# A change to a kernel

A Trainium2 kernel in raw Bass. Each change is traced through the code before it is run; then its result is given, and at the end why.

## The inputs

The reference program's inputs, by name, type and shape:

~~~text
L0_attn_x: float32 [32, 256, 128]
L0_attn_w_qkv: float32 [384, 128]
L0_attn_b_qkv: float32 [384]
L0_attn_w1_write: float32 [64, 128]
L0_attn_w2_write: float32 [64, 128]
L0_attn_w1_read: float32 [64, 128]
L0_attn_w2_read: float32 [64, 128]
L0_attn_w_out: float32 [128, 128]
L0_attn_b_out: float32 [128]
L0_attn_decay_logits: float32 [16]
L0_attn_bias_scale: float32 [16]
L0_ffn_Wg: float32 [128, 8]
L0_ffn_W1: float32 [8, 128, 256]
L0_ffn_W2: float32 [8, 128, 256]
L0_ffn_W3: float32 [8, 256, 128]
L0_c: float32 [32, 128]
L0_wmod: float32 [128, 768]
~~~

## The kernel

This version passes the check below. Parts that the changes do not touch are left out, as marked.

~~~python
import concourse.bass as bass
from concourse import mybir
from contextlib import ExitStack
fp32 = mybir.dt.float32
f32r = mybir.dt.float32r
bf16 = mybir.dt.bfloat16
i32 = mybir.dt.int32
u32 = mybir.dt.uint32
ALU = mybir.AluOpType
ACT = mybir.ActivationFunctionType
AX = mybir.AxisListType
P = 128
NB, T, D = 32, 256, 128
H, DH, PD = 16, 8, 4
NT = T // P
E, HF = 8, 256
NS, NR = 6, 6
# ... lines 18 to 25 left out
DIMS = NS * DH
LINES = NS * NR
PEAK0 = DIMS + LINES
TOP = PEAK0 + 3
MR = P // 2
INC = MR + LINES
LW = T + P
# ... lines 33 to 37 left out
        self.sem, self.per = sem, per
def wait(eng, signal, batch, k=None):
# ... lines 40 to 44 left out
JOBS = [
# ... lines 46 to 48 left out
    (3, 0, "attnT", -1, 1), (3, 1, "kq", 3, 0),
# ... lines 50 to 59 left out
def span(start, count):
    return slice(start, start + count) if isinstance(start, int) else bass.ds(start, count)
def one(batch):
    return span(batch, 1)
def live(batch):
    return not isinstance(batch, int) or 0 <= batch < NB
FILL = {(-3, 0, 1): [("norm", 0)], (-3, 1, 0): [("lines", 0)], (-3, 3, 1): [("kq", 0), ("v", 0)], (-3, 4, 1): [("norm", 1)],
        (-3, 7, 2): [("lineT", 0)],
        (-2, 0, 1): [("lines", 1)], (-2, 3, 1): [("kq", 1), ("v", 1)], (-2, 4, 1): [("norm", 2)], (-2, 7, 2): [("lineT", 1)],
        (-1, 0, 1): [("lines", 2)], (-1, 3, 1): [("kq", 2)], (-1, 4, 1): [("norm", 3)], (-1, 6, 1): [("max0", 0)],
# ... lines 70 to 85 left out
def build(nc, x, w_qkv, b_qkv, w1_write, w2_write, w1_read, w2_read, w_out, b_out,
          decay_logits, bias_scale, Wg, W1, W2, W3, c, wmod, out):
    with ExitStack() as whole:
# ... lines 89 to 109 left out
        QF = [queries[:, n] for n in range(2)]
# ... lines 111 to 117 left out
        dim_rows = [nc.dram_tensor(f"dim_rows{n}", (2, DIMS, H, T), bf16).ap() for n in range(3)]
        line_rows = [nc.dram_tensor(f"line_rows{n}", (2, LINES, H, LW), bf16).ap() for n in range(3)]
# ... lines 120 to 141 left out
        KT = [a(f"KT{n}", [P, H, T], bf16) for n in range(2)]
        KI = a("KI", [P, H, T], bf16)
        QI = a("QI", [P, H, T], bf16)
        VP = [a(f"VP{n}", [P, NT, H, 32]) for n in range(2)]
# ... lines 146 to 152 left out
def setup(nc, stack, sem, sb, v):
    x, mod, ident = v["x"], v["mod"], v["ident"]
    w_proj, decay = v["w_proj"], v["decay"]
    with stack:
# ... lines 157 to 190 left out
        with nc.Block() as block:
            @block.sync
            def _(sp):
                sp.dma_start(wq_raw[:], v["w_qkv"].rearrange("(m p) d -> p m d", p=P)).then_inc(ld_w, 16)
                for n, w in enumerate(("w1_write", "w1_read", "w2_write", "w2_read")):
                    sp.dma_start(wl_raw[:, n, :], v[w]).then_inc(ld_w, 16)
                for half in range(2):
                    for u in range(2):
                        c0 = half * 64 + u * 32
                        sp.dma_start(wo_raw[:, c0:c0 + 32].rearrange("o (j m) -> o j m", j=2),
                                     v["w_out"][:, half * 64:half * 64 + 64].rearrange("o (j u m) -> o u j m", u=2, j=2)[:, u])\
                          .then_inc(ld_w, 16)
                for n in range(8):
                    k = NB * NT // 8
                    sp.dma_start(v["x_all"][:, n * k * D:(n + 1) * k * D].rearrange("p (n d) -> p n d", d=D), xd[:, n * k:(n + 1) * k, :]).then_inc(ld_x, 16)
                sp.wait_ge(ld_x, 128)
            @block.gpsimd
            def _(pool):
# ... lines 209 to 257 left out
                for m in range(2):
                    step(nc.gpsimd.memset(v["KT"][m][64:96].rearrange("p h t -> p (h t)").bitcast(u32), ones_pair))
                    step(nc.gpsimd.memset(pairs(v["KT"][m])[0:PEAK0, :, P // 2:P], 0))
# ... lines 261 to 315 left out
            def _(dve):
# ... lines 317 to 321 left out
                for m in range(2):
                    nc.vector.memset(pairs(v["QF"][m])[0:PEAK0, :, 0:P // 2], 0)
# ... lines 324 to 375 left out
def attend(nc, whole, stack, sb, sem, signal, v):
    x_all, mod, ident = v["x_all"], v["mod"], v["ident"]
    run, onesb, trib, xg = v["run"], v["onesb"], v["trib"], v["xg"]
    dim_rows, line_rows = v["dim_rows"], v["line_rows"]
# ... lines 380 to 382 left out
    with stack.enter_context(ExitStack()):
        a = lambda name, shape, dt=fp32: sb(stack, name, shape, dt)
        KT, QF, KI, QI, VP = v["KT"], v["QF"], v["KI"], v["QI"], v["VP"]
# ... lines 386 to 412 left out
        PT = [a(f"PT{n}", [P, 6 * P]) for n in range(4)]
# ... lines 414 to 454 left out
        rows_loaded = [signal(f"rows_loaded{n}", 64) for n in range(2)]
        lines_loaded = [signal(f"lines_loaded{n}", 32) for n in range(2)]
        pre_ready, maxed = signal("pre_ready", 8), signal("maxed", 8)
# ... lines 458 to 461 left out
        sc_ready, exped, pv_ready = (signal(n, 8) for n in ("sc_ready", "exped", "pv_ready"))
# ... lines 463 to 480 left out
            .rearrange("p k (t x) -> p k t x", t=NT)[:, :, :, 0:2 * triple]
        def diagonal(bank_pair, n):
            return bank_pair[:, n, :].rearrange("p (t k) -> p t k", t=2)[:, :, 0:P]
        def seeded(p):
            return sc[:, 1024 * (p % 2):1024 * (p % 2) + 512].rearrange("p (n t k) -> p n t k", n=2, t=NT)
        def across(p):
            return sc[:, 512 + 256 * (p % 2):768 + 256 * (p % 2)].rearrange("p (n k) -> p n k", n=2)
        def from_first(weights, p, n):
            blocks = weights[:].rearrange("p (g k) -> p g k", g=6)
            return blocks[:, 2 * n:5 + n:4 - n, :] if p % 2 == 0 else blocks[:, n:3 + 2 * n:2 + n, :]
        def from_second(weights, p, n):
            blocks = weights[:].rearrange("p (g k) -> p g k", g=6)
            return blocks[:, 2 * n + 1, :] if p % 2 == 0 else blocks[:, 3 + 2 * n, :]
        def outer_products(eng, ops, jb):
            wait(eng, used["lines"], jb)
            wait(eng, crossed, jb - 1)
            settle(eng, outer_settled)
            for n in range(2):
                p1 = lines[:, n].rearrange("p t (i h) -> p t i h", h=H)
                p2 = lines[:, 2 + n].rearrange("p t (j h) -> p t j h", h=H)
                for t in range(NT):
                    last = ops.tensor_tensor(
                        outer[:, NT * n + t].rearrange("p (i j) h -> p i j h", i=PD),
                        p1[:, t].unsqueeze(2).broadcast_to([P, PD, PD, H]), p2[:, t].unsqueeze(1).broadcast_to([P, PD, PD, H]),
                        ALU.mult)
            last.then_inc(outered.sem, 1)
        def crosses(eng, ops, jb):
            wait(eng, outered, jb)
            wait(eng, squares, jb - 1)
            wait(eng, line_turn, jb - 1)
            by_kind = outer[:].rearrange("p (k t) f h -> p k t f h", k=2)
            ops.tensor_tensor(cross_first, by_kind[:, :, :, 1:4, :], by_kind[:, :, :, 4:13:4, :], ALU.subtract)
            for r, (f0, f1) in enumerate(((11, 14), (13, 7), (6, 9))):
                last = ops.tensor_tensor(cross_last[:, :, :, r, :], by_kind[:, :, :, f0, :], by_kind[:, :, :, f1, :], ALU.subtract)
            last.then_inc(crossed.sem, 1)
        def line_values(eng, ops, jb):
            wait(eng, root_squared, jb)
            a0, a1 = newton
            ops.tensor_tensor(a1[:], a0[:], norm_half[:], ALU.mult).then_inc(newton_step.sem, 1)
            wait(eng, newton_step, jb, 1)
            ops.tensor_tensor(a0[:], a1[:], three_halves[:].unsqueeze(2).broadcast_to([P, KT2, H]), ALU.add)\
              .then_inc(newton_step.sem, 1)
            wait(eng, newton_step, jb, 2)
            ops.tensor_tensor(a1[:], a0[:], root[:], ALU.mult).then_inc(newton_step.sem, 1)
            wait(eng, newton_step, jb, 3)
            ops.tensor_tensor(a0[:], a1[:], v["line_scale"][:], ALU.mult).then_inc(newton_step.sem, 1)
            wait(eng, newton_step, jb, 4)
            wait(eng, ready["lineT"], jb - 1)
            ops.tensor_tensor(line_tok[:].rearrange("p (k t) r h -> p k t r h", k=2),
                                    cross_all.rearrange("p k t (r h) -> p k t r h", h=H),
                                    a0[:].rearrange("p (k t) h -> p k t h", k=2).unsqueeze(3).broadcast_to([P, 2, NT, 6, H]), ALU.mult)\
              .then_inc(line_turn.sem, 1)
        def pad(eng, kind, group):
            _, rows = nc.values_load_multi_w_load_instructions(
                pad_at[0:1, group[0]:group[-1] + 1], engines=[kind], min_val=0, max_val=E * CAP - P,
                skip_runtime_bounds_check_because="the rows are worked out from counts on the chip and bounded there")
            for e, row in zip(group, rows):
                eng.dma_start(xg[span(row, P), :], pads[:, e, :]).then_inc(padded, 16)
        with nc.Block() as block:
            @block.sync
            def _(sp):
                def hold(signal, batch, k=None):
                    wait(sp, signal, batch, k)
                    settle(sp, sp_settled)
                def slots(rows):
                    return rows.rearrange("(s r) h t -> (r h) s t", s=NS)
                def spread(dst, parts, kq, done):
                    for s0, count, part in COMP_K if kq == 0 else COMP_Q:
                        src = parts[:, part:part + 1].broadcast_to([parts.shape[0], count, parts.shape[2]]) if kq == 0 else parts[:, 0:count]
                        sp.dma_start(dst[:, s0:s0 + count], src).then_inc(done, 16)
                def store_dims(jb):
                    for half in range(2):
                        hold(rows_loaded[half], jb - 3)
                    hold(dim_low, jb)
                    for kq in range(2):
                        spread(slots(dim_rows[jb % 3][kq]), dim_part[:, :, kq], kq, dims_stored.sem)
                def store_lines(jb):
                    for half in range(2):
                        hold(rows_loaded[half], jb - 3)
                        hold(lines_loaded[half], jb - 3)
# ... lines 561 to 576 stand in the diff
                    heads, done = slice(8 * half, 8 * half + 8), lines_loaded[half].sem
                    for kq, tile in ((0, KI), (1, QI)):
                        sp.dma_start(tile[MR:INC, heads, :], line_rows[jb % 3][kq, :, heads, 0:T]).then_inc(done, 16)
                def load_peaks(jb, par, half):
# ... lines 581 to 598 stand in the diff
                for n, w in enumerate(("W1", "W2")):
                    sp.dma_start(w_raw[:, :, n, :], v[w].rearrange("e p h -> p e h")).then_inc(v["w_loaded"], 16)
                sp.dma_start(v["w3"][:], v["W3"].rearrange("e (m p) d -> p e m d", p=P)).then_inc(v["w_loaded"], 16)
                sp.wait_ge(v["mod_stored"], 16)
                sp.wait_ge(init, 1)
                iterations(sp, body)
                sp.dma_start(xg[E * CAP:XROWS, :].rearrange("(n p) d -> p n d", p=P), pads[:, 8:16, :]).then_inc(padded, 16)
                sp.wait_ge(pads_known, 1)
                pad(sp, mybir.EngineType.SP, range(0, 4))
                sp.wait_ge(padded, 16 * (E + 1))
            @block.tensor
            def _(pe):
                def incidences(b, p):
                    if p % 4 == 0:
                        wait(pe, lines_loaded[p // 4], b)
                    wait(pe, exped, b, p - 1)
                    for n in range(2):
                        h = 2 * p + n
                        for t in range(NT):
                            blk = slice(t * P, (t + 1) * P)
                            last = nc.tensor.matmul(seeded(p)[:, n, t, :], KI[0:INC, h, blk], QI[0:INC, h, blk],
                                                    start=n == 0 and t == 0, stop=True, skip_group_check=True)
                    last.then_inc(inc_ready.sem, 1)
                def scores(b, par, p):
                    wait(pe, weighed, b, p + 1)
                    wait(pe, exped, b, p)
                    if p % 4 == 0:
                        wait(pe, peak_loaded[p // 4], b)
                    for n in range(2):
                        h = 2 * p + n
                        first, second = slice(0, P), slice(P, T)
                        nc.tensor.matmul(seeded(p)[:, n, 0, :], KT[par][0:TOP, h, first], QF[par][0:TOP, h, first], start=False, stop=True,
                                         skip_group_check=True)
                        nc.tensor.matmul(across(p)[:, n, :], KT[par][0:TOP, h, first], QF[par][0:TOP, h, second], start=True, stop=True)
                        last = nc.tensor.matmul(seeded(p)[:, n, 1, :], KT[par][0:TOP, h, second], QF[par][0:TOP, h, second],
                                                start=False, stop=True, skip_group_check=True)
                    last.then_inc(sc_ready.sem, 1)
                def prescores(b, par, p):
                    if p % 4 == 0:
                        wait(pe, rows_loaded[p // 4], b)
                    wait(pe, maxed, b, p)
                    for n in range(2):
                        h = 2 * p + n
                        nc.tensor.matmul(pre[:, n, 0:P], QF[par][0:DIMS + LINES, h, 0:P], KT[par][0:DIMS + LINES, h, 0:P], start=True, stop=False)
                        nc.tensor.matmul(pre[:, n, P:3 * P], QF[par][0:DIMS + LINES, h, P:T], KT[par][0:DIMS + LINES, h, :], start=False, stop=False)
                        last = nc.tensor.matmul(diagonal(pre, n), identb[:], causal[:].unsqueeze(1).broadcast_to([P, 2, P]),
                                                start=False, stop=True)
                    last.then_inc(pre_ready.sem, 1)
                def values_out(b, par, p):
                    if p == 0:
                        wait(pe, used["v"], b)
                    if p % 4 == 0:
                        wait(pe, head_out, b, p // 4)
                    wait(pe, exped, b, p + 3)
                    quad = p % 2
                    heads = [(32 * k, 2 * (p + 2 * (k // 2)) + k % 2, k % 2, PT[(p + 2 * (k // 2)) % 4]) for k in range(4)]
                    for row, h, n, weights in heads:
                        nc.tensor.matmul(pv[row:row + 32, quad, :].rearrange("p (g q) -> p g q", g=2), VP[par][:, 0, h, :],
                                         from_first(weights, p, n), start=True, stop=False)
                    for row, h, n, weights in heads:
                        last = nc.tensor.matmul(pv[row:row + 32, quad, P:T] if quad == 0 else pv[row:row + 32, quad, 0:P],
                                                VP[par][:, 1, h, :], from_second(weights, p, n), start=False, stop=True)
                    last.then_inc(pv_ready.sem, 2)
                def job(name, jb):
                    par = jb % 2
                    if (was := before(name, jb)) is not None:
                        wait(pe, used[was[0]], was[1])
                    B = bank[BANK[name]]
                    if name == "norm":
                        wait(pe, normed, jb)
                        for t in range(NT):
                            last = nc.tensor.transpose(B[:, t * P:(t + 1) * P], xhat[:, t, :], ident[:])
                    elif name == "kq":
                        wait(pe, used["norm"], jb)
                        for n in range(2):
                            last = nc.tensor.matmul(B[:, n * T:(n + 1) * T], w_proj[:, n * D:(n + 1) * D], hT[par][:, 1:T + 1],
                                                    start=True, stop=True)
                    elif name == "lines":
                        wait(pe, used["norm"], jb)
                        for t in range(NT):
# ... lines 679 to 713 left out
                    elif name == "res":
                        wait(pe, used["out"], jb)
                        for t in range(NT):
                            blk = slice(t * P, (t + 1) * P)
# ... lines 718 to 773 left out
            def _(dve):
                def body(b, par):
                    for p in range(8):
# ... lines 777 to 789 left out
                        if live(pb):
                            half, i = pp // 4, 2 * (pp % 4)
                            wait(dve, pre_ready, pb, pp + 1)
# ... lines 793 to 956 left out
            def _(act):
                def evacuate(name, jb, par):
                    B = bank[BANK[name]]
                    wait(act, ready[name], jb)
                    done = used[name].sem
                    if name == "norm":
                        wait(act, ready["v"], jb - 2)
                        nc.scalar.activation(hT[par][:, 1:T + 1], B[:, 0:T], ACT.Identity, bias=mod[:, 0, one(jb)],
                                             scale=mod[:, 1, one(jb)]).then_inc(done, 1)
                    elif name == "kq":
# ... lines 967 to 970 left out
                        last.then_inc(done, 1)
                    elif name == "lineT":
                        wait(act, line_low, jb - 1)
                        nc.scalar.activation(line_val[:].rearrange("p (n k) -> p n k", n=2)[:, :, 0:T],
                                             B[0:6 * H, :].rearrange("p (n k) -> p n k", n=2), ACT.Copy).then_inc(done, 1)
                    elif name == "lines":
                        wait(act, outered, jb - 1)
                        nc.scalar.activation(lines[:], B[:, :].rearrange("p (t s i) -> p s t i", t=NT, s=4), ACT.Copy).then_inc(done, 1)
                    elif name == "v":
                        wait(act, pv_ready, jb - 2)
                        nc.scalar.activation(VP[par][:, :, :, 0:DH], B[:, 0:T].rearrange("p (t h d) -> p t h d", t=NT, d=DH),
                                             ACT.Copy).then_inc(done, 1)
                    elif name[:-1] == "max":
                        half = int(name[-1])
                        wait(act, peak_loaded[half], jb - 1)
                        nc.scalar.activation(peakT[half][:], B[0:24, 0:T], ACT.Copy, scale=-1.0).then_inc(done, 1)
                    elif name == "attnT":
                        nc.scalar.activation(attnT[:], B[:, 0:T], ACT.Copy).then_inc(done, 1)
                    elif name == "out":
                        wait(act, ready["res"], jb - 1)
                        nc.scalar.activation(yT[:], B[:, 0:T], ACT.Identity, bias=v["gate_bias"][:, one(jb)],
                                             scale=mod[:, 2, one(jb)]).then_inc(done, 1)
                    elif name == "norm2":
                        wait(act, ready["back"], jb - 1)
                        nc.scalar.activation(h2T[:], B[:, 0:T], ACT.Identity, bias=mod[:, 3, one(jb)],
                                             scale=mod[:, 4, one(jb)]).then_inc(done, 1)
                    elif name == "back":
                        wait(act, scattered, jb - 2)
                        nc.scalar.activation(stage[par][:, :, :, 0:D], B[:, 0:T].rearrange("p (t d) -> p t d", t=NT).unsqueeze(2)
                                             .broadcast_to([P, NT, 2, D]), ACT.Copy).then_inc(done, 1)
# ... lines 1001 to 1005 left out
                def exponentials(b, p):
                    wait(act, sc_ready, b, p + 1)
                    wait(act, pv_ready, b, (-2, 0, 0, 0, 2, 4, 4, 4)[p])
                    window = slice(6 * P * (p % 2), 6 * P * (p % 2) + 6 * P)
# ... lines 1010 to 1015 left out
                def body(b, par):
                    for p in range(8):
# ... lines 1018 to 1046 left out
                        if p == 3 and live(b + 3):
                            wait(act, used["kq"], b + 3)
# ... lines 1049 to 1075 left out
                def weights_first(e):
                    if e == 0:
                        act.wait_ge(v["w_loaded"], 16 * 3)
                        wait(act, sc_ready, NB - 1)
                        wait(act, pre_ready, NB - 1)
                    nc.scalar.activation(w_hi[:, e, :], w_lo[:, e, :].bitcast(fp32), ACT.Copy).then_inc(w_high, 1)
                def normalise(jb, rs, nb, xhat, read, done):
# ... lines 1083 to 1087 left out
                    last.then_inc(done.sem, 1)
# ... lines 1089 to 1094 left out
            def _(pool):
# ... lines 1096 to 1150 left out
                def inverse_std(jb, var, mv, ve, nm, stepped, rs, done, nb, shift, last_read):
# ... lines 1152 to 1157 left out
                    nc.gpsimd.tensor_tensor(rs[:], ve[:], v["neg_half"][:], ALU.pow).then_inc(done.sem, 1)
                    wait(pool, done, jb)
# ... lines 1160 to 1204 left out
def experts(nc, whole, sb, sem, signal, v):
# ... lines 1206 to 1209 left out
    with whole.enter_context(ExitStack()) as stack:
# ... lines 1211 to 1250 left out
        def quarter(c):
            return c // 4, slice(4 * (c % 4), 4 * (c % 4) + 4)
        def eighth(o):
            return slice(o % 2 * QN // 2, (o % 2 + 1) * QN // 2)
# ... lines 1255 to 1258 left out
        with nc.Block() as block:
            @block.sync
            def _(sp):
                def body(i, count):
                    for r in range(count):
                        row, = known(mybir.EngineType.SP, row_i, one(tile_at(i, r)), XROWS - P)
                        if not (isinstance(i, int) and i == 0):
                            wait(sp, y_sent[r % 8], i - 1, 16 * (r // 8 + 1))
                        sp.dma_start(xt[r][:], xg[span(row, P), :]).then_inc(x_loaded[r].sem, 16)
                tiles(sp, body)
                for n in range(8):
                    sp.wait_ge(y_sent[n].sem, 16 * (TILES // 8))
                for o in range(8):
                    sp.dma_start(ya[o // 2][:, eighth(o)], yab_rows[0, :, o * QN // 2:(o + 1) * QN // 2]).then_inc(y_loaded[o], 16)
                for c in range(16):
                    q, n = quarter(c)
                    wait(sp, summed_odd if c % 2 else summed, c // 2)
                    sp.dma_start(outd[:, 2 * c:2 * c + 2], ya[q][:, n].rearrange("p (b t) d -> p b t d", t=NT)).then_inc(stored, 16)
                sp.wait_ge(stored, 16 * 16)
# ... lines 1278 to 1444 left out
~~~

## The check

Each version is built for the chip and then run in the instruction-level simulator with its race detector on. The run must end, and the outputs must be finite and agree with the reference within bounds. A version can fail by a data race, a semaphore race, a deadlock, NaN or inf, wrong values, a read of memory that it has not written, or a refusal by the build. The simulator fills memory that was never written with NaN and refuses most reads of bytes that still belong to an earlier tile. The race detector takes semaphore waits and drains, with what follows from them, as order. Queue order serves between TensorE's matmuls and transposes, except in the row-tile case below; on another engine it does not order a compute instruction's write after an earlier compute instruction's read, whatever the distance. It also counts as data races, when nothing orders them, two engines on one PSUM bank and 32-partition quadrant, reads included; two matmuls from different row tiles of one tiling mode into one bank and quadrant; and two Pool instructions in which different Q7 cores both read or both write the same 16 partitions, the cores being counted from each operand's start partition. A wait on an engine's compute instruction covers its earlier compute instructions. Most reads of SBUF or PSUM bytes last written under another tensor's name are refused, padding included.

## Change 1, to the kernel above

~~~diff
--- before.py
+++ after.py
@@ -561,16 +561,19 @@
                     hold(line_low, jb)
                     for kq in range(2):
                         spread(slots(line_rows[jb % 3][kq]), line_part[:, :, kq * LW:(kq + 1) * LW], kq, lines_stored.sem)
-                def load_rows(jb, par, half):
+                def load_dims(jb, par, half):
                     hold(dims_stored, jb)
+                    hold(sc_ready, jb - 2, 4 * half + 4)
+                    heads = slice(8 * half, 8 * half + 8)
+                    for kq, tile in ((0, KT[par]), (1, QF[par])):
+                        sp.dma_start(tile[0:DIMS, heads, :], dim_rows[jb % 3][kq, :, heads, :]).then_inc(rows_loaded[half].sem, 16)
+                def load_decayed(jb, par, half):
                     hold(lines_stored, jb)
                     hold(sc_ready, jb - 2, 4 * half + 4)
-                    hold(pre_ready, jb - 1, 4 * half + 1)
-                    heads, done = slice(8 * half, 8 * half + 8), rows_loaded[half].sem
+                    heads = slice(8 * half, 8 * half + 8)
                     for kq, tile in ((0, KT[par]), (1, QF[par])):
-                        sp.dma_start(tile[0:DIMS, heads, :], dim_rows[jb % 3][kq, :, heads, :]).then_inc(done, 16)
-                        sp.dma_start(tile[DIMS:DIMS + LINES, heads, kq * P:kq * P + P],
-                                     line_rows[jb % 3][kq, :, heads, T:LW]).then_inc(done, 16)
+                        sp.dma_start(tile[DIMS:PEAK0, heads, kq * P:kq * P + P], line_rows[jb % 3][kq, :, heads, T:LW])\
+                          .then_inc(rows_loaded[half].sem, 16)
                 def load_lines(jb, half):
                     hold(lines_stored, jb)
                     hold(inc_ready, jb - 1, 4 * half + 4)
@@ -581,18 +584,22 @@
                     hold(used[f"max{half}"], jb)
                     sp.dma_start(QF[par][PEAK0:TOP, 8 * half:8 * half + 8, :], peakT[half][:]).then_inc(peak_loaded[half].sem, 16)
                 def body(b, par):
+                    if live(b + 1):
+                        load_dims(b + 1, 1 - par, 1)
+                        load_decayed(b + 1, 1 - par, 1)
                     if live(b):
                         load_peaks(b, par, 1)
                     if live(b + 1):
-                        load_rows(b + 1, 1 - par, 1)
                         load_lines(b + 1, 0)
                     if live(b + 2):
                         store_lines(b + 2)
+                        load_dims(b + 2, par, 0)
                     if live(b + 1):
                         load_peaks(b + 1, 1 - par, 0)
+                    if live(b + 2):
+                        load_decayed(b + 2, par, 0)
+                    if live(b + 1):
                         load_lines(b + 1, 1)
-                    if live(b + 2):
-                        load_rows(b + 2, par, 0)
                     if live(b + 3):
                         store_dims(b + 3)
                 w_raw = v["w_lo"][:].bitcast(fp32).rearrange("p e (n h) -> p e n h", n=2)
~~~

### Trace

1. The hunks, in order.
   - Hunk 1 splits `load_rows` into `load_dims` (rows 0 to 48 of `KT[par]` and `QF[par]`, from `dim_rows`) and `load_decayed` (rows 48 to 84, from `line_rows`). Both increment `rows_loaded[half]`. `hold(pre_ready, jb - 1, 4 * half + 1)` disappears. `load_dims` holds `dims_stored` and `sc_ready`; `load_decayed` holds `lines_stored` and `sc_ready`.
   - Hunk 2 reorders the SP `body`. Half 1 of batch b+1 moves ahead of `load_peaks(b, par, 1)`. `load_dims(b + 2, par, 0)` moves ahead of `load_peaks(b + 1, 1 - par, 0)`. `load_decayed(b + 2, par, 0)` moves ahead of `load_lines(b + 1, 1)`.

2. Shapes. DIMS = 6*8 = 48, LINES = 36, PEAK0 = 84, so `DIMS:PEAK0` is the old `DIMS:DIMS + LINES`. `load_dims` issues two DMAs and `load_decayed` two, 16 each: 64 per batch and half. That matches `signal(f"rows_loaded{n}", 64)`. All four are plain SP copies between DRAM and SBUF, with no new operand form. Closed.

3. Do the loads overwrite rows still being read? `KT[par]` and `QF[par]` were last used by batch jb-2. Both halves hold `sc_ready, jb - 2, 4 * half + 4`, so scores p = 3 (or 7) of that batch have finished. Those scores waited on `peak_loaded[half]`, which follows `used["max0"]` or `used["max1"]`, and thus that half's prescores. The two functions write disjoint partition rows. Closed by the retained `sc_ready` hold.

4. Is DRAM staging written before it is read, and kept until it is read? `load_dims(b+2)` follows `store_dims(b+2)` from body b-1 and holds `dims_stored`. `load_decayed(b+2)` follows `store_lines(b+2)` in the same body and holds `lines_stored`. Reuse of `dim_rows[jb % 3]` is guarded by `hold(rows_loaded[half], jb - 3)`. That guard is sound only if a full count on `rows_loaded` means that batch's own four DMAs.

5. Can the new order deadlock? Body b first wants `sc_ready(b-1, 8)`, which needs peaks of b-1 that body b-1 already loaded at half 1. `load_dims(b+2, 0)` wants `sc_ready(b, 4)`, hence half-0 peaks of b, issued in body b-1, and half-0 incidence lines of b, also issued there. None of these printed requirements needs the later `load_peaks(b+1, 0)`. No cycle appears.

6. What did the removed `pre_ready` hold provide? It named batch jb-1, which uses the other buffer parity, so it was not a buffer-reuse guard. On PE, `prescores(b, par, p)` does `wait(pe, rows_loaded[p // 4], b)` at p = 0 and p = 4, and then increments `pre_ready`. Count `4 * half + 1` therefore proves that PE has passed its `rows_loaded[half]` wait for batch jb-1. It kept batch jb's increments from being issued while that wait was outstanding. Does another hold still imply this?

7. A middle trip: `load_dims(b+2, 0)` holds `sc_ready(b, 4)`. If PE places `prescores(b+1, 0)` before `scores(b, 3)`, PE program order supplies the lost proof. The PE body is left out, so this stays open for the steady state.

8. First trips, half 0. Body -2 issues `load_dims(0, 0)` and `load_decayed(0, 0)`: four DMAs that bring `rows_loaded[0]` from 0 to 64. Body -1 then runs `load_dims(0, 1)`, `load_decayed(0, 1)`, `load_lines(0, 0)`, `store_lines(1)` and `load_dims(1, 0)`.
   - The retained hold for jb = 1 is `sc_ready, -1, 4`. Batch -1 is not live, so this names a threshold below any count that batch 0 produces: 8*(-1)+4 = -4 by the evident counting. It orders nothing.
   - `hold(rows_loaded[half], jb - 3)` in `store_lines(1)` is for batch -2 and is equally empty. `load_lines(0, 0)` holds `inc_ready` of batch -1, also empty.
   - `dims_stored(1)` concerns stores to another DRAM slot and does not prove that PE has passed its wait for batch 0's loads.
   - `load_peaks(0, 0)`, whose `hold(used["max0"], 0)` would prove prescores of batch 0, used to precede this load and now follows it.

   So nothing printed places `load_dims(1, 0)` after PE's wait for 64. Before the change, `pre_ready(0, 1)` did so explicitly.

9. Could the producer of `line_low(1)`, which `store_lines(1)` holds, run after `prescores(0, 0)` and restore the order? Those lines are left out, and the printed dependences do not require it. `FILL` puts `lineT` 1 at (-2, 7), while `max0` of batch 0 stands at (-1, 6). The lines of batch 1 therefore appear ready early in body -1. This leaves some uncertainty about half 0.

10. Half 1 is a second test. Body -1 issues batch 0's 64. Body 0 begins with `load_dims(1, 1)`, holding `dims_stored(1)` and `sc_ready, -1, 8`, which comes to 0 and is empty. `load_peaks(0, 0)` holds `used["max0"]` of batch 0, which by its data needs prescores 0 to 3, whereas PE waits on `rows_loaded[1]` at p = 4; whether PE places that wait before `max0` is in left-out code. `store_dims(2)` holds `rows_loaded` of batch -1, which is empty. The old `pre_ready(0, 5)` covered exactly this. `load_peaks(0, 1)`, which needs `max1`, has also moved behind. Only incidental order in left-out code could cover it.

11. Does issue from the same SP queue make the counts safe? The Trainium skill's DMA page says completion is not FIFO per issuing engine. It also warns that two DMAs in flight sharing a semaphore can fill each other's counts, so a wait can pass before the first has landed. Two batch-1 DMAs add up to 32, so batch 0's wait for 64 can be met with up to 32 of its own increments missing. The queue does not close it.

12. Consequence: PE's `wait(pe, rows_loaded[p // 4], 0)` can be met by different sets of increments. `store_dims(3)`'s hold on `rows_loaded` of batch 0 is exposed too if nothing else has settled that count. Reading rows that have not landed would be a follow-on data race, but the ambiguous wait is the direct fault and does not depend on late bytes.

13. Weighing: shapes, buffer reuse and DRAM lifetimes close, and no cycle was found. The removed hold separated two batches on one DMA semaphore, and its apparent substitute, `sc_ready` of jb-2, is empty for jb = 1. The forecast is a semaphore race on `rows_loaded` around batches 0 and 1. The remaining doubt is whether left-out producers order those trips by accident.

Verdict before the run: it fails with a semaphore race (chance of passing: 13 in 100).

### Result

The version failed with a semaphore race.

~~~text
SemaphoreRace: SP (I-385) increments semaphore 172:rows_loaded0 from 64 to 80 and is not ordered after PE (I-2617)'s wait for it >= 64, which can be met by SP (I-343) (incremented it to 48), SP (I-344) (incremented it to 64) and also by SP (I-344) (incremented it to 64) and this update: on hardware the wait may pass after either.
~~~

## Trying a fix

Steps 6 and 8 found it: 64 is batch 0's total on `rows_loaded0`, and the update to 80 is batch 1's first in `load_dims`, unordered after PE's wait for 64. Restoring `hold(pre_ready, jb - 1, 4 * half + 1)` there covers both halves and, through SP order, the later `load_decayed`.

~~~diff
--- before.py
+++ after.py
@@ -565,4 +565,5 @@
                     hold(dims_stored, jb)
                     hold(sc_ready, jb - 2, 4 * half + 4)
+                    hold(pre_ready, jb - 1, 4 * half + 1)
                     heads = slice(8 * half, 8 * half + 8)
                     for kq, tile in ((0, KT[par]), (1, QF[par])):
~~~

PE increments `pre_ready` only after its `rows_loaded[half]` wait of that batch, so the next batch's increments follow that wait and all 64 it counted. The later `jb - 3` holds gain the same order. The risk is a deadlock from the earlier placement, but half 1 needs only loads of body b-1, and half 0 needs `prescores(b + 1, 0)`, which needs no later load. Counts stay at 64. A hidden fault in left-out code is the main doubt. Chance of passing: 90 in 100.

The patched version passed the check.

The pass confirms that the restored hold cures the race, with the split and the SP reorder kept; the patched version was not run on a chip. It gives up issuing a batch's row loads for a half before the previous batch's first prescores there are done. No run tested half 1 alone. The forecast's deadlock argument guessed at the left-out PE order; the pass shows only that this build ended.

## Why change 1 failed

The deciding rule is the one for a wait for at least a count: an increment that the wait did not count is safe if it is ordered after the wait, or after all the increments that it counted; here batch 1's was ordered after neither. The Trainium skill's DMA page gives the reason: two DMAs in flight on one semaphore can fill each other's counts. Before the change, `hold(pre_ready, jb - 1, 4 * half + 1)` in `load_rows` gave that order. On a chip PE's wait may pass after either set of increments (not run).

The trace in hindsight. The forecast was right. Steps 6 and 8 decided it, and step 11 supplied the rule. Steps 7 and 9 rested on left-out lines; the message settles 9 for half 0, since no unseen producer supplied the order, and leaves the steady state of 7 open. The half 1 fault of step 10 is not named by the message, and nothing shows it; in the patched version `load_dims(1, 1)` holds `pre_ready` of batch 0 at 4*1+1 = 5 in any case.

To carry over. When a change moves or splits instructions that increment one counting semaphore for several batches, or drops a wait before them, check that each next batch's increment is still held until the consumer has passed its wait for the previous count, or until every increment that the wait counts has landed. Check the first batches especially, where holds on earlier batches are empty.
